# Operand prefetch of the selective scan split by half, and the two inverse square roots moved to ScalarE

A Trainium2 kernel in Tile, reviewed for correctness before it was run.

## The reference

~~~python
import numpy as np
import jax
import jax.numpy as jnp
def _softmax(x, axis=-1):
    return jax.nn.softmax(x, axis=axis)
def _gelu(x):
    return jax.nn.gelu(x, approximate=True)
def _silu(x):
    return jax.nn.silu(x)
def _sigmoid(x):
    return jax.nn.sigmoid(x)
def _layernorm(x, axis=-1, eps=1e-5):
    m = jnp.mean(x, axis=axis, keepdims=True)
    v = jnp.var(x, axis=axis, keepdims=True)
    return (x - m) / jnp.sqrt(v + eps)
def _scatter_add(tgt, idx, src, axis=0):
    return tgt.at[idx].add(src)
def _segment_sum(src, seg, n):
    return jax.ops.segment_sum(src, seg, n)
kernel_name = 'mk_conv_preact_d2_conv_nhwc96_8543c6'
def setup_inputs(seed: int = 0):
    np.random.seed(seed)
    _w = jnp.asarray
    def _rec_inputs():
        import jax
        import jax.numpy as jnp
        _gk = jax.random.key(seed)
        x = -0.0001538 + 1 * jax.random.normal(jax.random.fold_in(_gk, 1), (16, 64, 64, 96), jnp.float32)
        return x
    x = _rec_inputs()
    def _L0_conv_setup():
        import jax, jax.numpy as jnp
        import numpy as np
        UP = 2
        def _rect_1d(N, cutoff, edge_val):
            lo = int(N * cutoff // 2)
            hi = int(N - lo)
            r = np.ones(N, dtype=np.float32)
            r[lo + 1:hi] = 0.0
            if cutoff * N % 2 == 0:
                r[lo] = edge_val
                r[hi] = edge_val
            return r
        def _rect_mask_rfft(N, cutoff, edge_val):
            r = _rect_1d(N, cutoff, edge_val)
            m = r[:, None] * r[None, :]
            return jnp.asarray(m[:, :N // 2 + 1])
        def _upsample_rfft(x):
            B, C, H, W = x.shape
            z = jnp.zeros((B, C, H, UP, W, UP), x.dtype)
            z = z.at[:, :, :, 0, :, 0].set(x)
            xu = z.reshape(B, C, H * UP, W * UP)
            mask = _rect_mask_rfft(W * UP, 1.0 / UP, 1.0)
            xf = jnp.fft.rfft2(xu) * (UP * UP) * mask
            return jnp.fft.irfft2(xf, s=(H * UP, W * UP)).astype(x.dtype)
        def _lpf_rfft(x, cutoff=0.5):
            H, W = (x.shape[-2], x.shape[-1])
            mask = _rect_mask_rfft(W, cutoff, 0.5)
            xf = jnp.fft.rfft2(x) * mask
            return jnp.fft.irfft2(xf, s=(H, W)).astype(x.dtype)
        key = jax.random.key(seed)
        ks = jax.random.split(key, 6)
        B, H, W, dim = (16, 64, 64, 96)
        hidden = 4 * dim
        x = jax.random.normal(ks[0], (B, H, W, dim), jnp.float32)
        W1 = jax.random.normal(ks[1], (hidden, dim), jnp.float32) * 0.02
        b1 = jnp.zeros((hidden,), jnp.float32)
        W2 = jax.random.normal(ks[2], (dim, hidden), jnp.float32) * 0.02
        b2 = jnp.zeros((dim,), jnp.float32)
        init_coef = jnp.asarray([0.0169394634313126, 0.5, 0.3078363963999393], jnp.float32)
        coef = jnp.tile(init_coef[None, :], (hidden, 1))
        return {'x': x, 'W1': W1, 'b1': b1, 'W2': W2, 'b2': b2, 'coef': coef}
    _L0_conv_all = _L0_conv_setup()
    _L0_conv_in = {k: v for k, v in _L0_conv_all.items() if k in ('W1', 'b1', 'W2', 'b2', 'coef', )}
    del _L0_conv_all
    def _L1_conv_setup():
        import jax, jax.numpy as jnp
        import numpy as np
        B_, H_, W_ = (4, 64, 64)
        D_MODEL, D_INNER, N_STATE, R_RANK, K_ = (96, 192, 16, 6, 4)
        EPS = 1e-05
        def silu(v):
            return v * jax.nn.sigmoid(v)
        def selective_scan(u, dts, As, Bs, Cs, Ds, dt_bias):
            delta = jax.nn.softplus(dts + dt_bias[None, :, :, None])
            dT = jnp.moveaxis(delta, -1, 0)
            uT = jnp.moveaxis(u, -1, 0)
            BT = jnp.moveaxis(Bs, -1, 0)
            CT = jnp.moveaxis(Cs, -1, 0)
            h0 = jnp.zeros((u.shape[0], K_, D_INNER, N_STATE), jnp.float32)
            def step(h, inps):
                dt, ut, bt, ct = inps
                h = jnp.exp(dt[..., None] * As[None]) * h + (dt * ut)[..., None] * bt[:, :, None, :]
                y = jnp.einsum('bkdn,bkn->bkd', h, ct)
                return (h, y)
            _, ys = jax.lax.scan(step, h0, (dT, uT, BT, CT))
            ys = jnp.moveaxis(ys, 0, -1)
            return ys + u * Ds[None, :, :, None]
        key = jax.random.key(seed)
        ks = jax.random.split(key, 8)
        d, dm = (D_INNER, D_MODEL)
        A = jnp.tile(jnp.arange(1, N_STATE + 1, dtype=jnp.float32)[None, :], (K_ * d, 1))
        return {'x': jax.random.normal(ks[0], (B_, H_, W_, dm), jnp.float32), 'in_proj_w': jax.random.normal(ks[1], (2 * d, dm), jnp.float32) * 0.02, 'conv_w': jax.random.normal(ks[2], (d, 1, 3, 3), jnp.float32) * 0.1, 'conv_b': jnp.zeros((d,), jnp.float32), 'x_proj_weight': jax.random.normal(ks[3], (K_, R_RANK + 2 * N_STATE, d), jnp.float32) * 0.05, 'dt_projs_weight': jax.random.normal(ks[4], (K_, d, R_RANK), jnp.float32) * 0.1, 'dt_projs_bias': jax.random.normal(ks[5], (K_, d), jnp.float32) * 0.1, 'A_logs': jnp.log(A), 'Ds': jnp.ones((K_ * d,), jnp.float32), 'out_norm_w': jnp.ones((d,), jnp.float32), 'out_norm_b': jnp.zeros((d,), jnp.float32), 'out_proj_w': jax.random.normal(ks[6], (dm, d), jnp.float32) * 0.02}
    _L1_conv_all = _L1_conv_setup()
    _L1_conv_in = {k: v for k, v in _L1_conv_all.items() if k in ('in_proj_w', 'conv_w', 'conv_b', 'x_proj_weight', 'dt_projs_weight', 'dt_projs_bias', 'A_logs', 'Ds', 'out_norm_w', 'out_norm_b', 'out_proj_w', )}
    del _L1_conv_all
    return {
        "x": x,
        "L0_conv_W1": _L0_conv_in["W1"],
        "L0_conv_b1": _L0_conv_in["b1"],
        "L0_conv_W2": _L0_conv_in["W2"],
        "L0_conv_b2": _L0_conv_in["b2"],
        "L0_conv_coef": _L0_conv_in["coef"],
        "L1_conv_in_proj_w": _L1_conv_in["in_proj_w"],
        "L1_conv_conv_w": _L1_conv_in["conv_w"],
        "L1_conv_conv_b": _L1_conv_in["conv_b"],
        "L1_conv_x_proj_weight": _L1_conv_in["x_proj_weight"],
        "L1_conv_dt_projs_weight": _L1_conv_in["dt_projs_weight"],
        "L1_conv_dt_projs_bias": _L1_conv_in["dt_projs_bias"],
        "L1_conv_A_logs": _L1_conv_in["A_logs"],
        "L1_conv_Ds": _L1_conv_in["Ds"],
        "L1_conv_out_norm_w": _L1_conv_in["out_norm_w"],
        "L1_conv_out_norm_b": _L1_conv_in["out_norm_b"],
        "L1_conv_out_proj_w": _L1_conv_in["out_proj_w"],
    }
def reference(x, L0_conv_W1, L0_conv_b1, L0_conv_W2, L0_conv_b2, L0_conv_coef, L1_conv_in_proj_w, L1_conv_conv_w, L1_conv_conv_b, L1_conv_x_proj_weight, L1_conv_dt_projs_weight, L1_conv_dt_projs_bias, L1_conv_A_logs, L1_conv_Ds, L1_conv_out_norm_w, L1_conv_out_norm_b, L1_conv_out_proj_w):
    import jax
    import jax.numpy as jnp
    def _L0_conv_ref(x, W1, b1, W2, b2, coef):
        import jax, jax.numpy as jnp
        import numpy as np
        UP = 2
        def _rect_1d(N, cutoff, edge_val):
            lo = int(N * cutoff // 2)
            hi = int(N - lo)
            r = np.ones(N, dtype=np.float32)
            r[lo + 1:hi] = 0.0
            if cutoff * N % 2 == 0:
                r[lo] = edge_val
                r[hi] = edge_val
            return r
        def _rect_mask_rfft(N, cutoff, edge_val):
            r = _rect_1d(N, cutoff, edge_val)
            m = r[:, None] * r[None, :]
            return jnp.asarray(m[:, :N // 2 + 1])
        def _upsample_rfft(x):
            B, C, H, W = x.shape
            z = jnp.zeros((B, C, H, UP, W, UP), x.dtype)
            z = z.at[:, :, :, 0, :, 0].set(x)
            xu = z.reshape(B, C, H * UP, W * UP)
            mask = _rect_mask_rfft(W * UP, 1.0 / UP, 1.0)
            xf = jnp.fft.rfft2(xu) * (UP * UP) * mask
            return jnp.fft.irfft2(xf, s=(H * UP, W * UP)).astype(x.dtype)
        def _lpf_rfft(x, cutoff=0.5):
            H, W = (x.shape[-2], x.shape[-1])
            mask = _rect_mask_rfft(W, cutoff, 0.5)
            xf = jnp.fft.rfft2(x) * mask
            return jnp.fft.irfft2(xf, s=(H, W)).astype(x.dtype)
        xc = jnp.transpose(x, (0, 3, 1, 2))
        xu = _upsample_rfft(xc)
        h = jnp.transpose(xu, (0, 2, 3, 1))
        h = h @ W1.T + b1
        h = coef[:, 0] + coef[:, 1] * h + coef[:, 2] * (h * h)
        h = h @ W2.T + b2
        hc = jnp.transpose(h, (0, 3, 1, 2))
        hl = _lpf_rfft(hc, cutoff=0.5)
        out = hl[:, :, ::2, ::2]
        return jnp.transpose(out, (0, 2, 3, 1))
    def _L1_conv_ref(x, in_proj_w, conv_w, conv_b, x_proj_weight, dt_projs_weight, dt_projs_bias, A_logs, Ds, out_norm_w, out_norm_b, out_proj_w):
        import jax, jax.numpy as jnp
        import numpy as np
        B_, H_, W_ = (4, 64, 64)
        D_MODEL, D_INNER, N_STATE, R_RANK, K_ = (96, 192, 16, 6, 4)
        EPS = 1e-05
        def silu(v):
            return v * jax.nn.sigmoid(v)
        def selective_scan(u, dts, As, Bs, Cs, Ds, dt_bias):
            delta = jax.nn.softplus(dts + dt_bias[None, :, :, None])
            dT = jnp.moveaxis(delta, -1, 0)
            uT = jnp.moveaxis(u, -1, 0)
            BT = jnp.moveaxis(Bs, -1, 0)
            CT = jnp.moveaxis(Cs, -1, 0)
            h0 = jnp.zeros((u.shape[0], K_, D_INNER, N_STATE), jnp.float32)
            def step(h, inps):
                dt, ut, bt, ct = inps
                h = jnp.exp(dt[..., None] * As[None]) * h + (dt * ut)[..., None] * bt[:, :, None, :]
                y = jnp.einsum('bkdn,bkn->bkd', h, ct)
                return (h, y)
            _, ys = jax.lax.scan(step, h0, (dT, uT, BT, CT))
            ys = jnp.moveaxis(ys, 0, -1)
            return ys + u * Ds[None, :, :, None]
        B, H, W, dm = x.shape
        d, N, R, K = (D_INNER, N_STATE, R_RANK, K_)
        L = H * W
        xz = jnp.einsum('bhwc,pc->bhwp', x, in_proj_w)
        xc, z = (xz[..., :d], xz[..., d:])
        z = silu(z)
        xc = jnp.transpose(xc, (0, 3, 1, 2))
        xc = jax.lax.conv_general_dilated(xc, conv_w, (1, 1), 'SAME', feature_group_count=d, dimension_numbers=('NCHW', 'OIHW', 'NCHW')) + conv_b[None, :, None, None]
        xc = silu(xc)
        x0 = xc.reshape(B, d, L)
        x1 = jnp.transpose(xc, (0, 1, 3, 2)).reshape(B, d, L)
        xs = jnp.stack([x0, x1, x0[..., ::-1], x1[..., ::-1]], axis=1)
        x_dbl = jnp.einsum('bkdl,kcd->bkcl', xs, x_proj_weight)
        dts, Bs, Cs = jnp.split(x_dbl, [R, R + N], axis=2)
        dts = jnp.einsum('bkrl,kdr->bkdl', dts, dt_projs_weight)
        As = -jnp.exp(A_logs).reshape(K, d, N)
        ys = selective_scan(xs, dts, As, Bs, Cs, Ds.reshape(K, d), dt_projs_bias)
        y_wh = (ys[:, 1] + ys[:, 3, :, ::-1]).reshape(B, d, W, H)
        y_wh = jnp.transpose(y_wh, (0, 1, 3, 2)).reshape(B, d, L)
        y = ys[:, 0] + ys[:, 2, :, ::-1] + y_wh
        y = jnp.transpose(y.reshape(B, d, H, W), (0, 2, 3, 1))
        mu = jnp.mean(y, axis=-1, keepdims=True)
        var = jnp.mean((y - mu) ** 2, axis=-1, keepdims=True)
        y = out_norm_w * (y - mu) * jax.lax.rsqrt(var + EPS) + out_norm_b
        y = y * z
        return jnp.einsum('bhwd,cd->bhwc', y, out_proj_w)
    def _gn(v, G=32, eps=1e-5):
        B_, H_, W_, C_ = v.shape
        g = v.reshape(B_, H_, W_, G, C_ // G)
        m = jnp.mean(g, axis=(1, 2, 4), keepdims=True)
        s = jnp.var(g, axis=(1, 2, 4), keepdims=True)
        return ((g - m) / jnp.sqrt(s + eps)).reshape(v.shape)
    def _ln_c(v, eps=1e-6):
        m = jnp.mean(v, axis=-1, keepdims=True)
        s = jnp.var(v, axis=-1, keepdims=True)
        return (v - m) / jnp.sqrt(s + eps)
    def _ln_t(v, eps=1e-5):
        m = jnp.mean(v, axis=-1, keepdims=True)
        s = jnp.var(v, axis=-1, keepdims=True)
        return (v - m) / jnp.sqrt(s + eps)
    def _to_tokens(v):
        B_, H_, W_, C_ = v.shape
        return v.reshape(B_, H_ * W_, C_)
    def _from_tokens(t, like):
        return t.reshape(like.shape)
    x = x + _L0_conv_ref(_gn(x), L0_conv_W1, L0_conv_b1, L0_conv_W2, L0_conv_b2, L0_conv_coef)
    x = x + _L1_conv_ref(_gn(x), L1_conv_in_proj_w, L1_conv_conv_w, L1_conv_conv_b, L1_conv_x_proj_weight, L1_conv_dt_projs_weight, L1_conv_dt_projs_bias, L1_conv_A_logs, L1_conv_Ds, L1_conv_out_norm_w, L1_conv_out_norm_b, L1_conv_out_proj_w)
    return x
~~~

## The kernel before

This version deadlocked:

~~~text
DeadlockException: Deadlock detected!
Tile delta_3752 (needed by I-3753, InstDMACopy from kernel.py::471) is waiting for a slot of tag 'delta' (without tag= or offset=, a tile's tag is its name) of pool 'sc_3' (bufs=3); all of that tag's slots are held by delta_3463, delta_3465, delta_3750.
Tile b_3820 (needed by I-3821, InstTensorTensor from kernel.py::512) is waiting for a slot of tag 'b' (without tag= or offset=, a tile's tag is its name) of pool 'sc_3' (bufs=3); all of that tag's slots are held by b_3758, b_3761, b_3817.
If the tiles on a line above must be live at the same time, raise bufs= for their tag or give some of them another tag.
  line 725, in kernel: with tile.TileContext(nc) as tc:
~~~

~~~python
from contextlib import ExitStack
import numpy as np
import concourse.bass as bass
import concourse.tile as tile
from concourse import mybir
from concourse._compat import with_exitstack
F32 = mybir.dt.float32
AF = mybir.ActivationFunctionType
ALU = mybir.AluOpType
AX = mybir.AxisListType
PSUM = bass.MemoryType.PSUM
C = 96
HW = 64
L = HW * HW
UPS = 2 * HW
HB = 3
DI = 2 * C
NS = 16
ND = 4
RANK = 6
T = 1024
NT = L // T
NQ = 4
QT = T // NQ
TB = 512
GEPS = 1e-5
NEPS = 1e-5
BOTH = "natural_log_exp_and_others"
SLICES = 470
@with_exitstack
def tile_two_blocks(
    ctx: ExitStack, tc: tile.TileContext,
    x, w1, w1t, b1, w2t, b2, coef, inpt, convw, convb, xpt, dtw, alog, dsk, onw, onb, opt,
    up, down, fold, ident, gmask, pmat, bumps, out, xs_d, z_d, x1_d, y_d,
):
    nc = tc.nc
    B = x.shape[0] - 1
    const = ctx.enter_context(tc.tile_pool(name="const", bufs=1))
    dram = ctx.enter_context(tc.tile_pool(name="dram", bufs=2, space=bass.MemoryType.DRAM))
    def load(src, name):
        t = const.tile(list(src.shape), F32, name=name)
        nc.sync.dma_start(out=t, in_=src)
        return t
    w1t_s = load(w1t, "w1t_s")
    b1_s = load(b1, "b1_s")
    up_s = load(up, "up_s")
    down_s = load(down, "down_s")
    ident_s = load(ident, "ident_s")
    gmask_s = load(gmask, "gmask_s")
    bumps_s = load(bumps, "bumps_s")
    convb_s = load(convb, "convb_s")
    xpt_s = load(xpt, "xpt_s")
    dtw_s = load(dtw, "dtw_s")
    fold_s = load(fold, "fold_s")
    a_s = load(alog, "a_s")
    pmat_s = load(pmat, "pmat_s")
    zwt_s = const.tile([C, DI], F32, name="zwt_s")
    nc.sync.dma_start(out=zwt_s, in_=inpt[:, DI:2 * DI])
    one_s = const.tile([128, 1], F32, name="one_s")
    nc.gpsimd.memset(one_s, 1.0)
    mean_s = const.tile([128, 1], F32, name="mean_s")
    nc.gpsimd.memset(mean_s, 1.0 / DI)
    w2c_s = const.tile([128, HB, C], F32, name="w2c_s")
    mt_s = const.tile([C, C], F32, name="mt_s")
    cb_s = const.tile([C, 1], F32, name="cb_s")
    wtap_s = const.tile([C, 9, DI], F32, name="wtap_s")
    pd_s = const.tile([128, 2, DI], F32, name="pd_s")
    ow_s = const.tile([128, 2, C], F32, name="ow_s")
    ob_s = const.tile([128, 2, C], F32, name="ob_s")
    with tc.tile_pool(name="setup", bufs=1) as sp, tc.tile_pool(name="setup_ps", bufs=1, space=PSUM) as spp:
        w1_r = sp.tile([128, HB, C], F32, name="w1_r")
        nc.sync.dma_start(out=w1_r, in_=w1)
        w2_r = sp.tile([128, HB, C], F32, name="w2_r")
        nc.sync.dma_start(out=w2_r, in_=w2t)
        cf = sp.tile([128, HB, 3], F32, name="cf")
        nc.sync.dma_start(out=cf, in_=coef)
        b2_r = sp.tile([C, 1], F32, name="b2_r")
        nc.sync.dma_start(out=b2_r, in_=b2)
        w2c1 = sp.tile([128, HB, C], F32, name="w2c1")
        cv = sp.tile([128, HB], F32, name="cv")
        for j in range(HB):
            nc.vector.tensor_scalar(w2c_s[:, j, :], w2_r[:, j, :], cf[:, j, 2:3], None, ALU.mult)
            nc.vector.tensor_scalar(w2c1[:, j, :], w2_r[:, j, :], cf[:, j, 1:2], None, ALU.mult)
            nc.vector.tensor_scalar(
                cv[:, j:j + 1], b1_s[:, j:j + 1], cf[:, j, 1:2], cf[:, j, 0:1], ALU.mult, ALU.add
            )
        m_ps = spp.tile([C, C], F32, name="m_ps")
        for j in range(HB):
            nc.tensor.matmul(m_ps, lhsT=w1_r[:, j, :], rhs=w2c1[:, j, :], start=(j == 0), stop=(j == HB - 1))
        nc.vector.tensor_copy(mt_s, m_ps)
        cb_ps = spp.tile([C, 1], F32, name="cb_ps")
        for j in range(HB):
            nc.tensor.matmul(cb_ps, lhsT=w2_r[:, j, :], rhs=cv[:, j:j + 1], start=(j == 0), stop=(j == HB - 1))
        nc.vector.tensor_add(cb_s, cb_ps, b2_r)
        inx = sp.tile([C, DI], F32, name="inx")
        nc.sync.dma_start(out=inx, in_=inpt[:, 0:DI])
        cw = sp.tile([C, 9, DI], F32, name="cw")
        nc.sync.dma_start(out=cw, in_=convw.partition_broadcast(C))
        for t in range(9):
            nc.vector.tensor_mul(wtap_s[:, t, :], cw[:, t, :], inx)
        nc.scalar.activation(a_s, a_s, AF.Exp)
        nc.vector.tensor_scalar(a_s, a_s, -1.0, None, ALU.mult)
        dsk_r = sp.tile([128, 2, ND], F32, name="dsk_r")
        nc.sync.dma_start(out=dsk_r, in_=dsk)
        dsum = sp.tile([128, 2], F32, name="dsum")
        nc.vector.tensor_reduce(dsum, dsk_r, AX.X, ALU.add)
        nc.vector.memset(dsum[0:64, 1:2], 1.0)
        on_r = sp.tile([128, 2, 2], F32, name="on_r")
        nc.sync.dma_start(out=on_r[:, :, 0], in_=onw)
        nc.sync.dma_start(out=on_r[:, :, 1], in_=onb)
        op_r = sp.tile([128, 2, C], F32, name="op_r")
        nc.sync.dma_start(out=op_r, in_=opt)
        for i in range(2):
            nc.vector.tensor_scalar(pd_s[:, i, :], pmat_s[:, i, :], dsum[:, i:i + 1], None, ALU.mult)
            nc.vector.tensor_scalar(ow_s[:, i, :], op_r[:, i, :], on_r[:, i, 0:1], None, ALU.mult)
            nc.vector.tensor_scalar(ob_s[:, i, :], op_r[:, i, :], on_r[:, i, 1:2], None, ALU.mult)
        zero = sp.tile([128, L], F32, name="zero")
        nc.vector.memset(zero, 0.0)
        nc.sync.dma_start(out=x1_d[0], in_=zero[0:C, :])
        for v in range(3):
            nc.sync.dma_start(out=xs_d[0, v], in_=zero)
        for h in range(2):
            nc.sync.dma_start(out=z_d[0, C * h:C * h + C], in_=zero[0:C, :])
            for r in range(2):
                nc.sync.dma_start(out=y_d[0, r, C * h:C * h + C], in_=zero[0:C, :])
    b16 = ctx.enter_context(tc.tile_pool(name="b16", bufs=1))
    b24 = ctx.enter_context(tc.tile_pool(name="b24", bufs=1))
    b12 = ctx.enter_context(tc.tile_pool(name="b12", bufs=1))
    b2p = ctx.enter_context(tc.tile_pool(name="b2", bufs=9))
    small = ctx.enter_context(tc.tile_pool(name="small", bufs=2))
    bps = ctx.enter_context(tc.tile_pool(name="b_ps", bufs=2, space=PSUM))
    def bank(shape, name):
        return bps.tile(shape, F32, name=name, tag="bank")
    def piece(shape, name):
        return b2p.tile(shape, F32, name=name, tag="piece")
    def norm(xt):
        s = small.tile([C, 8], F32, name="gs")
        for t in range(8):
            junk = piece([C, TB], "junk")
            nc.scalar.activation(junk, xt[:, TB * t:TB * t + TB], AF.Identity, accum_out=s[:, t:t + 1])
            if t % 2:
                yield
        m_ps = bank([C, 8], "m_ps")
        nc.tensor.matmul(m_ps, lhsT=gmask_s, rhs=s, start=True, stop=True)
        yield
        junk8 = small.tile([C, 8], F32, name="junk8")
        nmean = small.tile([C, 1], F32, name="nmean")
        nc.scalar.activation(junk8, m_ps, AF.Identity, scale=-1.0, accum_out=nmean)
        yield
        s2 = small.tile([C, 8], F32, name="gs2")
        for t in range(8):
            junk = piece([C, TB], "junk")
            nc.scalar.activation(
                junk, xt[:, TB * t:TB * t + TB], AF.Square, bias=nmean, accum_out=s2[:, t:t + 1]
            )
            if t % 2:
                yield
        v_ps = bank([C, 8], "v_ps")
        nc.tensor.matmul(v_ps, lhsT=gmask_s, rhs=s2, start=True, stop=True)
        yield
        var = small.tile([C, 1], F32, name="var")
        nc.scalar.activation(junk8, v_ps, AF.Identity, accum_out=var)
        yield
        rg = small.tile([C, 1], F32, name="rg")
        nc.vector.tensor_scalar(rg, var, GEPS, -0.5, ALU.add, ALU.pow)
        nb = small.tile([C, 1], F32, name="nb")
        nc.vector.tensor_mul(nb, nmean, rg)
        yield
        return rg, nb
    def front(xi, so):
        x_c = x[xi].rearrange("b h c w -> (b c) h w")
        x_h = x[xi].rearrange("b h c w -> (b h) c w")
        xt = b16.tile([C, L], F32, name="xt", tag="b16")
        nc.sync.dma_start(out=xt.rearrange("c (h w) -> c h w", w=HW), in_=x_c)
        for _ in range(4):
            yield
        rg, nb = yield from norm(xt)
        s_d = dram.tile([UPS, C, HW], F32, name="s_d")
        for half in range(2):
            t2 = b24.tile([UPS, HW, C], F32, name="t2", tag="b24")
            for q in range(2):
                p0 = 64 * half + 32 * q
                t1 = b12.tile([HW, 32, C], F32, name="t1", tag="b12")
                for cg in range(3):
                    xr = []
                    for i in range(2):
                        t = piece([128, 8, HW], "xr")
                        for a in range(2):
                            c0 = 48 * a + 16 * cg + 8 * i
                            nc.sync.dma_start(out=t[64 * a:64 * a + 64], in_=x_h[:, c0:c0 + 8, :])
                        xr.append(t)
                    yield
                    yield
                    u_ps = [bank([HW, 16, 32], "u_ps") for _ in range(2)]
                    for k in range(16):
                        for a in range(2):
                            on = slice(64 * a, 64 * a + 64)
                            nc.tensor.matmul(
                                u_ps[a][:, k, :], lhsT=xr[k // 8][on, k % 8, :], rhs=up_s[on, p0:p0 + 32],
                                start=True, stop=True,
                            )
                        if k == 7:
                            yield
                    yield
                    for a in range(2):
                        c0 = 48 * a + 16 * cg
                        nc.scalar.copy(t1[:, :, c0:c0 + 16].rearrange("w p c -> w c p"), u_ps[a])
                        yield
                o_last = None
                for g in range(8):
                    xu_ps = bank([C, 4, UPS], "xu_ps")
                    for p in range(4):
                        nc.tensor.matmul(
                            xu_ps[:, p, :], lhsT=t1[:, 4 * g + p, :], rhs=up_s[0:HW, :], start=True, stop=True
                        )
                    yield
                    xu = piece([C, 4, UPS], "xu")
                    nc.scalar.activation(xu, xu_ps, AF.Identity, scale=rg, bias=nb)
                    if o_last is not None:
                        nc.scalar.copy(*o_last)
                    hsq = []
                    for j in range(HB):
                        h_ps = bank([128, 4 * UPS], "h_ps")
                        nc.tensor.matmul(
                            h_ps, lhsT=w1t_s[:, 128 * j:128 * (j + 1)], rhs=xu.rearrange("c p q -> c (p q)"),
                            start=True, stop=True,
                        )
                        yield
                        hs = piece([128, 4 * UPS], "hsq")
                        nc.scalar.activation(hs, h_ps, AF.Square, bias=b1_s[:, j:j + 1])
                        hsq.append(hs)
                    o_ps = bank([UPS, 4, C], "o_ps")
                    for p in range(4):
                        nc.tensor.matmul(o_ps[:, p, :], lhsT=xu[:, p, :], rhs=mt_s, start=True, stop=False)
                        for j in range(HB):
                            nc.tensor.matmul(
                                o_ps[:, p, :], lhsT=hsq[j][:, UPS * p:UPS * (p + 1)], rhs=w2c_s[:, j, :],
                                start=False, stop=(j == HB - 1),
                            )
                        if p == 1:
                            yield
                    o_last = (t2[:, 32 * q + 4 * g:32 * q + 4 * g + 4, :], o_ps)
                yield
                nc.scalar.copy(*o_last)
            sd = None
            for cg in range(12):
                d_ps = bank([HW, 8, HW], "d_ps")
                for k in range(8):
                    nc.tensor.matmul(
                        d_ps[:, k, :], lhsT=t2[:, :, 8 * cg + k], rhs=down_s, start=True, stop=True
                    )
                if sd is not None:
                    nc.sync.dma_start(out=s_d[64 * half:64 * half + 64, 8 * cg - 8:8 * cg, :], in_=sd)
                yield
                sd = piece([HW, 8, HW], "sd")
                nc.scalar.copy(sd, d_ps)
            yield
            nc.sync.dma_start(out=s_d[64 * half:64 * half + 64, 88:96, :], in_=sd)
        s = b24.tile([UPS, C, HW], F32, name="s", tag="b24")
        nc.sync.dma_start(out=s, in_=s_d)
        x1 = b16.tile([C, L], F32, name="x1", tag="b16")
        nc.sync.dma_start(out=x1.rearrange("c (h w) -> c h w", w=HW), in_=x_c)
        for _ in range(10):
            yield
        x1v = x1.rearrange("c (h w) -> c w h", w=HW)
        for j0 in range(0, HW, 8):
            e_ps = bank([C, 8, HW], "e_ps")
            for j in range(8):
                nc.tensor.matmul(e_ps[:, j, :], lhsT=s[:, :, j0 + j], rhs=down_s, start=True, stop=True)
            yield
            dst = x1v[:, j0:j0 + 8, :]
            nc.vector.scalar_tensor_tensor(dst, e_ps, cb_s, dst, ALU.add, ALU.add)
        yield
        nc.sync.dma_start(out=x1_d[so].rearrange("b c l -> (b c) l"), in_=x1)
        rg, nb = yield from norm(x1)
        xgp = b24.tile([C, HW + 2, HW + 2], F32, name="xgp", tag="b24")
        for edge in (xgp[:, 0, :], xgp[:, HW + 1, :], xgp[:, 1:HW + 1, 0], xgp[:, 1:HW + 1, HW + 1]):
            nc.vector.memset(edge, 0.0)
        for t in range(8):
            nc.scalar.activation(
                xgp[:, 8 * t + 1:8 * t + 9, 1:HW + 1],
                x1[:, TB * t:TB * t + TB].rearrange("c (h w) -> c h w", w=HW), AF.Identity, scale=rg, bias=nb,
            )
            yield
        stores = []
        for i, n in ((0, 128), (1, 64)):
            col = b16.tile([n, L], F32, name="col", tag="b16")
            for t in range(8):
                c_ps = bank([n, 8, HW], "c_ps")
                for tap in range(9):
                    dy, dx = divmod(tap, 3)
                    nc.tensor.matmul(
                        c_ps, lhsT=wtap_s[:, tap, 128 * i:128 * i + n],
                        rhs=xgp[:, 8 * t + dy:8 * t + dy + 8, dx:dx + HW], start=(tap == 0), stop=(tap == 8),
                    )
                    if tap % 3 == 2 and tap < 8:
                        yield
                z_ps = bank([n, 8, HW], "z_ps")
                nc.tensor.matmul(
                    z_ps, lhsT=zwt_s[:, 128 * i:128 * i + n], rhs=xgp[:, 8 * t + 1:8 * t + 9, 1:HW + 1],
                    start=True, stop=True,
                )
                for to, of in stores:
                    nc.sync.dma_start(out=to, in_=of)
                yield
                row, z = piece([n, TB], "row"), piece([n, TB], "z")
                nc.scalar.activation(
                    row, c_ps.rearrange("c h w -> c (h w)"), AF.Silu, bias=convb_s[0:n, i:i + 1]
                )
                nc.scalar.activation(
                    col.rearrange("c (w h) -> c w h", h=HW)[:, :, 8 * t:8 * t + 8],
                    c_ps.rearrange("c h w -> c w h"), AF.Silu, bias=convb_s[0:n, i:i + 1],
                )
                nc.scalar.activation(z, z_ps.rearrange("c h w -> c (h w)"), AF.Silu)
                nc.scalar.preload_act_table_set(BOTH)
                cols = slice(TB * t, TB * t + TB)
                stores = [
                    (xs_d[so, 2 * i, 0:n, cols].rearrange("b c l -> (b c) l"), row),
                    (z_d[so, 128 * i:128 * i + n, cols].rearrange("b c l -> (b c) l"), z),
                ]
            yield
            for to, of in stores:
                nc.sync.dma_start(out=to, in_=of)
            stores = []
            to = xs_d[so, 1, :, :] if i == 0 else xs_d[so, 2, 64:128, :]
            nc.sync.dma_start(out=to.rearrange("b c l -> (b c) l"), in_=col)
    def finish(si, oi):
        ycol = [b24.tile([128, L], F32, name="ycol0", tag="b24"), b16.tile([64, L], F32, name="ycol1", tag="b16")]
        nc.sync.dma_start(out=ycol[0], in_=y_d[si, 1, 0:128, :].rearrange("b c l -> (b c) l"))
        nc.sync.dma_start(out=ycol[1], in_=y_d[si, 1, 128:DI, :].rearrange("b c l -> (b c) l"))
        for _ in range(6):
            yield
        def flat(a):
            return a.rearrange("b c l -> (b c) l")
        for t in range(8):
            cols = slice(TB * t, TB * t + TB)
            y0, u0, yu = piece([128, TB], "y0"), piece([128, TB], "u0"), piece([128, TB], "yu")
            nc.sync.dma_start(out=y0, in_=flat(y_d[si, 0, 0:128, cols]))
            nc.sync.dma_start(out=u0, in_=flat(xs_d[si, 0, :, cols]))
            nc.sync.dma_start(out=yu[0:64], in_=flat(y_d[si, 0, 128:DI, cols]))
            nc.sync.dma_start(out=yu[64:128], in_=flat(xs_d[si, 2, 0:64, cols]))
            yield
            yield
            z0, z1, xt = piece([128, TB], "z0"), piece([64, TB], "z1"), piece([C, TB], "xt")
            nc.sync.dma_start(out=z0, in_=flat(z_d[si, 0:128, cols]))
            nc.sync.dma_start(out=z1, in_=flat(z_d[si, 128:DI, cols]))
            nc.sync.dma_start(out=xt, in_=flat(x1_d[si, :, cols]))
            yc = []
            for ob, n in ((0, 128), (1, 64)):
                oc = slice(128 * ob, 128 * ob + n)
                y_ps = bank([n, 8, HW], "yc")
                for i, (w, of) in enumerate(((pmat_s[:, 0, oc], y0), (pd_s[:, 0, oc], u0), (pd_s[:, 1, oc], yu))):
                    nc.tensor.matmul(
                        y_ps, lhsT=w, rhs=of.rearrange("c (h w) -> c h w", w=HW), start=(i == 0), stop=False
                    )
                yield
                for i in range(2):
                    nc.tensor.matmul(
                        y_ps, lhsT=pmat_s[0:128 if i == 0 else 64, i, oc],
                        rhs=ycol[i].rearrange("c (w h) -> c h w", h=HW)[:, 8 * t:8 * t + 8, :],
                        start=False, stop=(i == 1),
                    )
                yc.append(y_ps.rearrange("c h w -> c (h w)"))
                yield
            sq0, yz0 = piece([128, TB], "sq0"), piece([128, TB], "yz0")
            nc.scalar.activation(sq0, yc[0], AF.Square)
            nc.vector.tensor_mul(yz0, yc[0], z0)
            yield
            sq1, yz1 = piece([64, TB], "sq1"), piece([64, TB], "yz1")
            nc.scalar.activation(sq1, yc[1], AF.Square)
            nc.vector.tensor_mul(yz1, yc[1], z1)
            v_ps = bank([128, 4], "v_ps")
            o_ps = bank([128, 4, C], "o_ps")
            for m in range(4):
                px = slice(128 * m, 128 * m + 128)
                nc.tensor.matmul(v_ps[:, m:m + 1], lhsT=sq0[:, px], rhs=mean_s, start=True, stop=False)
                nc.tensor.matmul(v_ps[:, m:m + 1], lhsT=sq1[:, px], rhs=mean_s[0:64], start=False, stop=True)
            for m in range(2):
                px = slice(128 * m, 128 * m + 128)
                nc.tensor.matmul(o_ps[:, m, :], lhsT=yz0[:, px], rhs=ow_s[:, 0, :], start=True, stop=False)
                nc.tensor.matmul(o_ps[:, m, :], lhsT=yz1[:, px], rhs=ow_s[0:64, 1, :], start=False, stop=True)
            yield
            r = small.tile([128, 4], F32, name="r")
            nc.vector.tensor_scalar(r, v_ps, NEPS, -0.5, ALU.add, ALU.pow)
            for m in range(2, 4):
                px = slice(128 * m, 128 * m + 128)
                nc.tensor.matmul(o_ps[:, m, :], lhsT=yz0[:, px], rhs=ow_s[:, 0, :], start=True, stop=False)
                nc.tensor.matmul(o_ps[:, m, :], lhsT=yz1[:, px], rhs=ow_s[0:64, 1, :], start=False, stop=True)
            yield
            o = piece([128, 4, C], "o")
            for m in range(4):
                nc.scalar.activation(o[:, m, :], o_ps[:, m, :], AF.Identity, scale=r[:, m:m + 1])
            e_ps = bank([128, 4, C], "oe_ps")
            for m in range(4):
                px = slice(128 * m, 128 * m + 128)
                nc.tensor.matmul(e_ps[:, m, :], lhsT=z0[:, px], rhs=ob_s[:, 0, :], start=True, stop=False)
                nc.tensor.matmul(e_ps[:, m, :], lhsT=z1[:, px], rhs=ob_s[0:64, 1, :], start=False, stop=False)
                nc.tensor.matmul(e_ps[:, m, :], lhsT=xt[:, px], rhs=ident_s[0:C, 0:C], start=False, stop=True)
            yield
            nc.vector.tensor_add(o, o, e_ps)
            yield
            nc.sync.dma_start(out=out[oi, cols, :].rearrange("b (m p) c -> (b p) m c", p=128), in_=o)
    blocks = [(0, 0, 0), (0, 2, 0), (2, 0, 0), (2, 2, 1), (1, 0, 1), (1, 2, 1)]
    steps = [(0, lc) for lc in range(NT)] + [(1, lc) for lc in range(NT - 1, -1, -1)]
    def scan(si, background):
        with ExitStack() as es:
            pj = es.enter_context(tc.tile_pool(name="sc_pj", bufs=1))
            up_ = es.enter_context(tc.tile_pool(name="sc_u", bufs=3))
            cp = es.enter_context(tc.tile_pool(name="sc_bc", bufs=5))
            p3 = es.enter_context(tc.tile_pool(name="sc_3", bufs=3))
            p2 = es.enter_context(tc.tile_pool(name="sc_2", bufs=2))
            yp = es.enter_context(tc.tile_pool(name="sc_y", bufs=1))
            stp = es.enter_context(tc.tile_pool(name="sc_st", bufs=2))
            aps = es.enter_context(tc.tile_pool(name="sc_aps", bufs=2, space=PSUM))
            yps = es.enter_context(tc.tile_pool(name="sc_yps", bufs=1, space=PSUM))
            gps = es.enter_context(tc.tile_pool(name="sc_gps", bufs=1, space=PSUM))
            def project(pair, lc, out):
                out["rows"] = rows = dram.tile([2, 2 * NS, T], F32, name="rows")
                out["delta"] = [dram.tile([128, T], F32, name=f"delta_d{v}") for v in range(3)]
                out["dtu"] = [dram.tile([128, T], F32, name=f"dtu_d{v}") for v in range(3)]
                for t in range(0, T, TB):
                    u = []
                    for v in range(3):
                        uv = up_.tile([128, TB], F32, name="u")
                        nc.sync.dma_start(
                            out=uv, in_=xs_d[si, v, :, lc * T + t:lc * T + t + TB].rearrange("b c l -> (b c) l")
                        )
                        u.append(uv)
                    yield
                    yield
                    pp = gps.tile([128, TB], F32, name="pp", tag="g")
                    for v in range(3):
                        nc.tensor.matmul(pp, lhsT=xpt_s[:, pair, v, :], rhs=u[v], start=(v == 0), stop=(v == 2))
                    yield
                    pr = pj.tile([128, TB], F32, name="pr")
                    nc.scalar.activation(pr, pp, AF.Identity, bias=bumps_s)
                    for i, v in enumerate((0, 2, 1)):
                        s = gps.tile([128, TB], F32, name="s", tag="g")
                        nc.tensor.matmul(s, lhsT=dtw_s[:, pair, v, :], rhs=pr, start=True, stop=True)
                        yield
                        if i == 0:
                            for r in range(2):
                                nc.sync.dma_start(
                                    out=rows[r, :, t:t + TB], in_=pr[64 * r:64 * r + 2 * NS, :]
                                )
                        e = pj.tile([128, TB], F32, name="e")
                        d = pj.tile([128, TB], F32, name="d")
                        nc.scalar.activation(e, s, AF.Abs)
                        nc.scalar.activation(e, e, AF.Exp, scale=-1.0)
                        yield
                        nc.scalar.activation(d, e, AF.Ln, bias=one_s)
                        yield
                        nc.vector.scalar_tensor_tensor(d, s, 0.0, d, ALU.max, ALU.add)
                        nc.scalar.activation(s, e, AF.Identity, bias=one_s)
                        yield
                        nc.vector.scalar_tensor_tensor(s, s, -1.0, e, ALU.add, ALU.subtract)
                        nc.vector.tensor_sub(s, d, s)
                        yield
                        dtu = pj.tile([128, TB], F32, name="dtu")
                        delta = pj.tile([128, TB], F32, name="delta")
                        nc.vector.tensor_mul(dtu, s, u[v])
                        nc.scalar.copy(delta, s)
                        nc.sync.dma_start(out=out["delta"][v][:, t:t + TB], in_=delta)
                        nc.sync.dma_start(out=out["dtu"][v][:, t:t + TB], in_=dtu)
            def fetch(ctx, bi):
                v, s0, r = blocks[bi]
                got = []
                for what in ("delta", "dtu"):
                    for e in range(2):
                        t = p3.tile([128, T], F32, name=what)
                        nc.sync.dma_start(
                            out=t, in_=ctx[what][v][32 * (s0 + e):32 * (s0 + e) + 32, :].unsqueeze(0).to_broadcast(
                                [NQ, 32, T]
                            )
                        )
                        got.append(t)
                return got[0:2], got[2:4]
            def fetch_bc(ctx, r, j):
                got = []
                for what in range(2):
                    t = cp.tile([128, T], F32, name="bt" if what == 0 else "ct")
                    first = NS * what + NQ * j
                    nc.sync.dma_start(
                        out=t, in_=ctx["rows"][r, first:first + NQ, :].unsqueeze(1).to_broadcast([NQ, 32, T])
                    )
                    got.append(t)
                return got
            ypart = {}
            def fetch_y0(lc, bi):
                y0 = yp.tile([128, 2 * QT], F32, name="y0")
                nc.sync.dma_start(out=y0, in_=ypart[lc, bi])
                return y0
            units = [(si_, bi, j) for si_ in range(len(steps)) for bi in range(len(blocks)) for j in range(NQ)]
            ctxs = [{} for _ in steps]
            for _ in project(*steps[0], ctxs[0]):
                pass
            bc = {(0, j): fetch_bc(ctxs[0], 0, j) for j in range(NQ)}
            ops = {0: fetch(ctxs[0], 0)}
            y0s, states, ys = {}, [None] * len(blocks), {}
            def group(n, e):
                st, bi, _ = units[n]
                v, s0, r = blocks[bi]
                return 2 * steps[st][0] + r, s0 + e if v < 2 else 4 + e
            das, bs, hcs = {}, {}, {}
            def decay(n, e):
                k, g = group(n, e)
                da = aps.tile([128, T], F32, name="da")
                nc.scalar.activation(da, ops[n // NQ][0][e], AF.Exp, scale=a_s[:, k, g, units[n][2]:units[n][2] + 1])
                das[n, e] = da
            def drive(n, e):
                b = p3.tile([128, T], F32, name="b")
                nc.gpsimd.tensor_mul(b, ops[n // NQ][1][e], bc[blocks[units[n][1]][2], units[n][2]][0])
                bs[n, e] = b
            def recur(n, e, out):
                st, bi, j = units[n]
                pair, lc = steps[st]
                first = st % NT == 0
                da, b = das.pop((n, e)), bs.pop((n, e))
                before = 0.0 if first else states[bi][0][:, e, j:j + 1]
                if pair == 0:
                    nc.vector.tensor_tensor_scan(out, da, b, before, ALU.mult, ALU.add)
                else:
                    nc.vector.tensor_tensor_scan(out[:, ::-1], da[:, ::-1], b[:, ::-1], before, ALU.mult, ALU.add)
            def keep(n, e, h):
                st, bi, j = units[n]
                if st % NT < NT - 1:
                    end = h[:, T - 1:T] if steps[st][0] == 0 else h[:, 0:1]
                    nc.scalar.copy(states[bi][1][:, e, j:j + 1], end)
            def read_out(n):
                st, bi, j = units[n]
                pair, lc = steps[st]
                if j == 0:
                    ys[n // NQ] = yps.tile([128, 2, QT], F32, name="y")
                y = ys[n // NQ]
                if j == 0 and pair == 1:
                    nc.tensor.matmul(
                        y.rearrange("p e t -> p (e t)"), lhsT=ident_s, rhs=y0s.pop((lc, bi)), start=True,
                        stop=False, skip_group_check=True,
                    )
                for e in range(2):
                    hc = hcs.pop((n, e))
                    for q in range(NQ):
                        nc.tensor.matmul(
                            y[32 * q:32 * q + 32, e, :], lhsT=fold_s, rhs=hc[:, QT * q:QT * q + QT],
                            start=(pair == 0 and j == 0 and e == 0), stop=(j == NQ - 1), skip_group_check=True,
                        )
            def store(n):
                st, bi, _ = units[n]
                pair, lc = steps[st]
                v, s0, r = blocks[bi]
                yt = yp.tile([128, 2, QT], F32, name="yt")
                nc.scalar.copy(yt, ys.pop(n // NQ))
                if pair == 0:
                    part = dram.tile([128, 2 * QT], F32, name="part", tag=f"part{lc}_{bi}")
                    ypart[lc, bi] = part
                    nc.sync.dma_start(out=part, in_=yt.rearrange("p e t -> p (e t)"))
                else:
                    for e in range(2):
                        g = s0 + e if v < 2 else 4 + e
                        nc.sync.dma_start(
                            out=y_d[si, r, 32 * g:32 * g + 32, T * lc:T * lc + T].rearrange(
                                "b c (q t) -> b q c t", q=NQ
                            ),
                            in_=yt[:, e, :],
                        )
            for e in range(2):
                drive(0, e)
                decay(0, e)
            gen, bg_n = None, 0
            last = len(units) - 1
            def slot(k):
                nonlocal gen, bg_n
                if gen is not None and next(gen, 0) == 0:
                    gen = None
                while bg_n < SLICES * (2 * k + 1) // (2 * len(units) - 8):
                    bg_n += 1
                    if next(background, 0) == 0:
                        break
            for n, (st, bi, j) in enumerate(units):
                pair, lc = steps[st]
                v, s0, r = blocks[bi]
                m = n // NQ
                if j == 0:
                    if bi == 0 and st + 1 < len(steps):
                        gen = project(*steps[st + 1], ctxs[st + 1])
                    new = stp.tile([128, 2, NQ], F32, name="new", tag=f"st{bi}")
                    states[bi] = (states[bi][1] if states[bi] else None, new)
                if j == 1:
                    if bi + 1 < len(blocks):
                        ops[m + 1] = fetch(ctxs[st], bi + 1)
                    elif n + NQ <= last:
                        if gen is not None:
                            for _ in gen:
                                pass
                            gen = None
                        ops[m + 1] = fetch(ctxs[st + 1], 0)
                    if n + NQ <= last and steps[units[n + NQ - 1][0]][0] == 1:
                        st2, bi2, _ = units[n + NQ - 1]
                        y0s[steps[st2][1], bi2] = fetch_y0(steps[st2][1], bi2)
                if n < last:
                    drive(n + 1, 0)
                h = das[n, 0]
                recur(n, 0, h)
                if n < last:
                    drive(n + 1, 1)
                keep(n, 0, h)
                hc = p2.tile([128, T], F32, name="hc")
                nc.vector.tensor_mul(hc, h, bc[r, j][1])
                hcs[n, 0] = hc
                if n < last:
                    decay(n + 1, 0)
                if n:
                    read_out(n - 1)
                slot(2 * n)
                if n and units[n - 1][2] == NQ - 1:
                    store(n - 1)
                h = p2.tile([128, T], F32, name="h")
                recur(n, 1, h)
                keep(n, 1, h)
                if n < last:
                    decay(n + 1, 1)
                nc.gpsimd.tensor_mul(h, h, bc[r, j][1])
                hcs[n, 1] = h
                slot(2 * n + 1)
                if bi == 2:
                    bc[1, j] = fetch_bc(ctxs[st], 1, j)
                elif bi == len(blocks) - 1 and st + 1 < len(steps):
                    bc[0, j] = fetch_bc(ctxs[st + 1], 0, j)
                ops.pop(m - 1, None)
            read_out(last)
            store(last)
            for _ in background:
                pass
    def both(*gens):
        for g in gens:
            yield from g
    def at(i):
        return bass.ds(i, 1)
    with tc.manual_schedule():
        for _ in front(at(0), at(1)):
            pass
    with tc.For_i(0, B, 1) as i:
        with tc.manual_schedule():
            scan(at(i + 1), both(finish(at(i), at(i)), front(at(i + 1), at(i + 2))))
    with tc.manual_schedule():
        for _ in finish(at(B), at(B)):
            pass
def _low_pass(n, edge):
    r = np.zeros(n)
    lo = n // 4
    r[:lo] = 1.0
    r[n - lo + 1:] = 1.0
    r[lo] = r[n - lo] = edge
    k = np.arange(n)
    return (np.cos(2 * np.pi * (np.outer(k, k) % n) / n) @ r) / n
def _constants():
    p, j = np.arange(UPS)[:, None], np.arange(HW)[None, :]
    up = 2.0 * _low_pass(UPS, 1.0)[(p - 2 * j) % UPS]
    down = _low_pass(UPS, 0.5)[(2 * j - p) % UPS]
    c = np.arange(C)
    p128, c32 = np.arange(128), np.arange(32)
    bumps = np.zeros((128, 1))
    bumps[[2 * NS + RANK, 64 + 2 * NS + RANK]] = 1.0
    made = {
        "up": np.concatenate([up.T, up.T]),
        "down": down,
        "fold": p128[:, None] % 32 == c32[None, :],
        "ident": np.eye(128),
        "gmask": (c[:, None] // 3 == c[None, :] // 3) / (3.0 * L),
        "pmat": _blocks(np.eye(DI) - 1.0 / DI),
        "bumps": bumps,
    }
    return {k: np.ascontiguousarray(v, dtype=np.float32) for k, v in made.items()}
def _blocks(a):
    return np.stack([a[0:128], np.concatenate([a[128:], a[128:]])], axis=1)
def _layout(i):
    xpt = np.zeros((128, 2, 3, 128), np.float32)
    dtw = np.zeros((128, 2, 3, 128), np.float32)
    xw = i["L1_conv_x_proj_weight"]
    for k in range(ND):
        p, o = k // 2, 64 * (k % 2)
        rows = np.concatenate([xw[k, RANK:], xw[k, :RANK]]).T
        xpt[:, p, k % 2, o:o + 2 * NS + RANK] = rows[0:128]
        xpt[o:o + 64, p, 2, o:o + 2 * NS + RANK] = rows[128:]
        steps = np.concatenate([i["L1_conv_dt_projs_weight"][k].T, i["L1_conv_dt_projs_bias"][k][None, :]])
        at = slice(o + 2 * NS, o + 2 * NS + RANK + 1)
        dtw[at, p, k % 2, :] = steps[:, 0:128]
        dtw[at, p, 2, o:o + 64] = steps[:, 128:]
    alog = i["L1_conv_A_logs"].reshape(ND, DI // 32, 32, NQ, NQ).transpose(4, 2, 0, 1, 3)
    w1, w2 = i["L0_conv_W1"], i["L0_conv_W2"]
    x = i["x"].transpose(0, 1, 3, 2)
    laid = {
        "x": np.concatenate([x, x[0:1]]),
        "w1": w1.reshape(HB, 128, C).swapaxes(0, 1),
        "w1t": w1.T,
        "b1": i["L0_conv_b1"].reshape(HB, 128).T,
        "w2t": w2.T.reshape(HB, 128, C).swapaxes(0, 1),
        "b2": i["L0_conv_b2"].reshape(C, 1),
        "coef": i["L0_conv_coef"].reshape(HB, 128, 3).swapaxes(0, 1),
        "inpt": i["L1_conv_in_proj_w"].T,
        "convw": i["L1_conv_conv_w"].reshape(DI, 9).T,
        "convb": _blocks(i["L1_conv_conv_b"]),
        "xpt": xpt,
        "dtw": dtw,
        "alog": alog.reshape(128, ND, DI // 32, NQ),
        "dsk": _blocks(i["L1_conv_Ds"].reshape(ND, DI).T),
        "onw": _blocks(i["L1_conv_out_norm_w"]),
        "onb": _blocks(i["L1_conv_out_norm_b"]),
        "opt": _blocks(i["L1_conv_out_proj_w"].T),
    }
    return {k: np.ascontiguousarray(v) for k, v in laid.items()}
def kernel(**inputs):
    import concourse.bacc as bacc
    from concourse.bass_utils import run_bass_kernel_spmd
    arrays = {**_layout({k: np.asarray(v) for k, v in inputs.items()}), **_constants()}
    B = arrays["x"].shape[0] - 1
    nc = bacc.Bacc("TRN2", target_bir_lowering=False, num_devices=1)
    args = {
        k: nc.dram_tensor(f"in_{k}", a.shape, mybir.dt.from_np(a.dtype), kind="ExternalInput").ap()
        for k, a in arrays.items()
    }
    args["out"] = nc.dram_tensor("out_0", (B + 1, L, C), F32, kind="ExternalOutput").ap()
    for name, shape in (("xs_d", (3, 128, L)), ("z_d", (DI, L)), ("x1_d", (C, L)), ("y_d", (2, DI, L))):
        args[name] = nc.dram_tensor(name, (B + 2,) + shape, F32, kind="Internal").ap()
    with tile.TileContext(nc) as tc:
        tile_two_blocks(tc, **args)
    r = run_bass_kernel_spmd(nc, [{f"in_{k}": a for k, a in arrays.items()}], core_ids=[0])
    y = r.results[0]["out_0"]
    return np.ascontiguousarray(y[1:].reshape(B, HW, HW, C))
~~~

## The change

The scan keeps its broadcast `dtu` and `delta` operands in three-slot rings. The change fetches the next block's first half at `j == 1` and its second half at the end of `j == 2`, when the current block's first half has been used for the last time, so the sync queue no longer waits on a `dtu` or `delta` slot that later work must free. The inverse square roots of both normalisations become Ln followed by Exp(-0.5·) on ScalarE, with epsilon held in constant bias tiles. Both functions sit in the `BOTH` activation set.

~~~diff
--- before.py
+++ after.py
@@ -57,8 +57,12 @@
     zwt_s = const.tile([C, DI], F32, name="zwt_s")
     nc.sync.dma_start(out=zwt_s, in_=inpt[:, DI:2 * DI])
     one_s = const.tile([128, 1], F32, name="one_s")
     nc.gpsimd.memset(one_s, 1.0)
+    eps_g = const.tile([128, 1], F32, name="eps_g")
+    nc.gpsimd.memset(eps_g, GEPS)
+    eps_n = const.tile([128, 1], F32, name="eps_n")
+    nc.gpsimd.memset(eps_n, NEPS)
     mean_s = const.tile([128, 1], F32, name="mean_s")
     nc.gpsimd.memset(mean_s, 1.0 / DI)
     w2c_s = const.tile([128, HB, C], F32, name="w2c_s")
     mt_s = const.tile([C, C], F32, name="mt_s")
@@ -161,9 +165,10 @@
         var = small.tile([C, 1], F32, name="var")
         nc.scalar.activation(junk8, v_ps, AF.Identity, accum_out=var)
         yield
         rg = small.tile([C, 1], F32, name="rg")
-        nc.vector.tensor_scalar(rg, var, GEPS, -0.5, ALU.add, ALU.pow)
+        nc.scalar.activation(var, var, AF.Ln, bias=eps_g[0:C])
+        nc.scalar.activation(rg, var, AF.Exp, scale=-0.5)
         nb = small.tile([C, 1], F32, name="nb")
         nc.vector.tensor_mul(nb, nmean, rg)
         yield
         return rg, nb
@@ -380,9 +385,10 @@
                 nc.tensor.matmul(o_ps[:, m, :], lhsT=yz0[:, px], rhs=ow_s[:, 0, :], start=True, stop=False)
                 nc.tensor.matmul(o_ps[:, m, :], lhsT=yz1[:, px], rhs=ow_s[0:64, 1, :], start=False, stop=True)
             yield
             r = small.tile([128, 4], F32, name="r")
-            nc.vector.tensor_scalar(r, v_ps, NEPS, -0.5, ALU.add, ALU.pow)
+            nc.scalar.activation(r, v_ps, AF.Ln, bias=eps_n)
+            nc.scalar.activation(r, r, AF.Exp, scale=-0.5)
             for m in range(2, 4):
                 px = slice(128 * m, 128 * m + 128)
                 nc.tensor.matmul(o_ps[:, m, :], lhsT=yz0[:, px], rhs=ow_s[:, 0, :], start=True, stop=False)
                 nc.tensor.matmul(o_ps[:, m, :], lhsT=yz1[:, px], rhs=ow_s[0:64, 1, :], start=False, stop=True)
@@ -461,21 +467,20 @@
                         nc.vector.tensor_mul(dtu, s, u[v])
                         nc.scalar.copy(delta, s)
                         nc.sync.dma_start(out=out["delta"][v][:, t:t + TB], in_=delta)
                         nc.sync.dma_start(out=out["dtu"][v][:, t:t + TB], in_=dtu)
-            def fetch(ctx, bi):
+            def fetch(ctx, bi, e):
                 v, s0, r = blocks[bi]
                 got = []
-                for what in ("delta", "dtu"):
-                    for e in range(2):
-                        t = p3.tile([128, T], F32, name=what)
-                        nc.sync.dma_start(
-                            out=t, in_=ctx[what][v][32 * (s0 + e):32 * (s0 + e) + 32, :].unsqueeze(0).to_broadcast(
-                                [NQ, 32, T]
-                            )
+                for what in ("dtu", "delta"):
+                    t = p3.tile([128, T], F32, name=what)
+                    nc.sync.dma_start(
+                        out=t, in_=ctx[what][v][32 * (s0 + e):32 * (s0 + e) + 32, :].unsqueeze(0).to_broadcast(
+                            [NQ, 32, T]
                         )
-                        got.append(t)
-                return got[0:2], got[2:4]
+                    )
+                    got.append(t)
+                return got
             def fetch_bc(ctx, r, j):
                 got = []
                 for what in range(2):
                     t = cp.tile([128, T], F32, name="bt" if what == 0 else "ct")
@@ -494,9 +499,9 @@
             ctxs = [{} for _ in steps]
             for _ in project(*steps[0], ctxs[0]):
                 pass
             bc = {(0, j): fetch_bc(ctxs[0], 0, j) for j in range(NQ)}
-            ops = {0: fetch(ctxs[0], 0)}
+            ops = {(0, e): fetch(ctxs[0], 0, e) for e in range(2)}
             y0s, states, ys = {}, [None] * len(blocks), {}
             def group(n, e):
                 st, bi, _ = units[n]
                 v, s0, r = blocks[bi]
@@ -504,13 +509,13 @@
             das, bs, hcs = {}, {}, {}
             def decay(n, e):
                 k, g = group(n, e)
                 da = aps.tile([128, T], F32, name="da")
-                nc.scalar.activation(da, ops[n // NQ][0][e], AF.Exp, scale=a_s[:, k, g, units[n][2]:units[n][2] + 1])
+                nc.scalar.activation(da, ops[n // NQ, e][1], AF.Exp, scale=a_s[:, k, g, units[n][2]:units[n][2] + 1])
                 das[n, e] = da
             def drive(n, e):
                 b = p3.tile([128, T], F32, name="b")
-                nc.gpsimd.tensor_mul(b, ops[n // NQ][1][e], bc[blocks[units[n][1]][2], units[n][2]][0])
+                nc.gpsimd.tensor_mul(b, ops[n // NQ, e][0], bc[blocks[units[n][1]][2], units[n][2]][0])
                 bs[n, e] = b
             def recur(n, e, out):
                 st, bi, j = units[n]
                 pair, lc = steps[st]
@@ -586,15 +591,19 @@
                     new = stp.tile([128, 2, NQ], F32, name="new", tag=f"st{bi}")
                     states[bi] = (states[bi][1] if states[bi] else None, new)
                 if j == 1:
                     if bi + 1 < len(blocks):
-                        ops[m + 1] = fetch(ctxs[st], bi + 1)
+                        ahead = ctxs[st], bi + 1
                     elif n + NQ <= last:
                         if gen is not None:
                             for _ in gen:
                                 pass
                             gen = None
-                        ops[m + 1] = fetch(ctxs[st + 1], 0)
+                        ahead = ctxs[st + 1], 0
+                    else:
+                        ahead = None
+                    if ahead:
+                        ops[m + 1, 0] = fetch(*ahead, 0)
                     if n + NQ <= last and steps[units[n + NQ - 1][0]][0] == 1:
                         st2, bi2, _ = units[n + NQ - 1]
                         y0s[steps[st2][1], bi2] = fetch_y0(steps[st2][1], bi2)
                 if n < last:
@@ -625,9 +634,10 @@
                 if bi == 2:
                     bc[1, j] = fetch_bc(ctxs[st], 1, j)
                 elif bi == len(blocks) - 1 and st + 1 < len(steps):
                     bc[0, j] = fetch_bc(ctxs[st + 1], 0, j)
-                ops.pop(m - 1, None)
+                if j == 2 and ahead:
+                    ops[m + 1, 1] = fetch(*ahead, 1)
             read_out(last)
             store(last)
             for _ in background:
                 pass
~~~

## The check

The check is the build for the chip, then a run in the instruction-level simulator with its race detector on. The run must end, and the outputs must be finite and agree with the reference within bounds. The ways it can end:

A. it passes
B. a data race: two accesses to the same memory (SBUF, PSUM or DRAM) that nothing orders, a PSUM bank conflict among them
C. a semaphore race: a wait that different increments can meet, or an increment or clear that is not ordered with a wait and can change what the wait sees
D. deadlock or hang: instructions wait on each other for ever, whether the build finds the cycle, the simulator stops, or the run times out
E. NaN or inf turns up in an output or on the way
F. wrong values: finite, but they differ from the reference by more than the check allows
G. a read of memory that was never written or still holds another tile's data, or an access out of bounds
H. the build refuses the kernel: no space, an operand or instruction that the hardware rules do not allow, or a check of the builder such as low-precision accumulation
I. the chip stops the program with an error

## The review, before the run

**Slots of `dtu` and `delta` (3 each).** This is what deadlocked, so it comes first. The tiles are written in the order (m,0), (m,1), (m+1,0), (m+1,1).
- `ops[m + 1, 0] = fetch(*ahead, 0)` at unit 4m+1 needs the slot of (m-1,1). Its last readers are `drive` and `decay` for unit 4m-1, issued in iteration 4m-2, which is earlier.
- `ops[m + 1, 1] = fetch(*ahead, 1)` at the end of unit 4m+2 needs the slot of (m,0). Its last readers are `drive(n + 1, 0)` and `decay(n + 1, 0)` of that same iteration, both above it.
- First use of (m+1,·) is in iteration 4m+3, after both fetches.
- `ahead` is set at every `j == 1` before `j == 2` reads it, and is None only in the last block.

**`b` (3).** `drive(n+1,0)` takes the slot freed by `recur(n-1,1)`. `drive(n+1,1)` takes the one freed by `recur(n,0)`, which stands just above it. The old complaint about `b` followed from the blocked sync queue.

**Least trusted place: `y0` (1 slot).** `fetch_y0` at `j == 1` precedes `read_out(n - 1)`, which reads the old `y0`. The DMA therefore waits on a later instruction. That matmul is the first PE instruction after the fetch. Its input, the old `y0`, and the `y` bank come from earlier code. Nothing it needs sits behind the blocked sync queue, so there is no cycle.

**Other rings.**
- `bt`/`ct` (5): four are live, and each new fetch takes the slot of the previous `j`, whose `drive` and C multiplies are issued. Safe.
- `da` (2), `hc` (2), `h` (2), `yt` (1) and the `st{bi}` states (2): every reuse follows its last reader in program order.
- `piece` (9): `finish` has at most 8 live tiles. `bank` (2): never more than two live, `o_last` included.
- DRAM `rows`, `delta_d*`, `dtu_d*`: `project` for st+2 starts after the last fetch from st.

**Project finishes in time.** It has 2·(3+15)=36 yields, so 37 calls at two slots per unit end in block 4. `fetch_bc(ctxs[st + 1], 0, j)` starts in block 5. Background pacing runs about twice as fast as `SLICES` suggests, but its roughly 463 slices simply end early.

**PSUM.** `da` takes 4 banks, `y` 1, `g` 1 and `bank` 2, which is 8. In `y`, the pair-0 start falls on e=0, j=0 in each quadrant. e=1 then finds clear bits and overwrites, in line with the Trainium skill's PSUM page. Pair 1 opens with the full-bank identity matmul. `v_ps`, `o_ps` and `e_ps` finish each column group before the next starts. ScalarE and VectorE both read `s`, `yc` and `da`, and Tile orders accesses to one bank.

**SBUF.** Constants are about 23.9 KB, the block pools 72.2 KB and the scan pools 115.1 KB. That is about 211.2 KB of about 212,800 bytes, so the two epsilon columns fit with little to spare.

**DRAM between images.** The scan uses slot i+1, `finish` slot i and `front` slot i+2. The loop's back edge orders iterations. Slot 0 is zero-filled, and its output row is dropped.

**New arithmetic.** `eps_g[0:C]` and `eps_n` match the partition counts 96 and 128. `var` and `v_ps` are averaged squares, so Ln sees at least about 1e-5 even for the zero image. exp(-0.5·ln v) equals v^-0.5 within activation error. In-place `var` and `r` are same-engine dependencies that Tile tracks.

**Layouts.**
- `alog`, B and C all use partition 32·state+channel, and `fold` sums over state.
- Groups 4 and 5 serve both halves of `v == 2`.
- The reverse pass walks `lc` downwards and carries `h[:, 0:1]`.
- The D term sums four directions through `pd_s`, with ones on rows 0–63 of block 1.

Chances: A 0.75, B 0.04, C 0.01, D 0.08, E 0.01, F 0.04, G 0.02, H 0.04, I 0.01.

Forecast: A

## The result

The version passed the check.

## Why

**Operand rings, where the earlier try deadlocked.** In the old code one `fetch` at `j == 1` wrote both halves.

- First line of the report. The waiter `delta_3752` comes from line 471, the DMA in `fetch`, at `j == 1`. With three slots in rotation it needs the slot of the current block's first half, `delta_3463` on that reading. The last reader of that tile is `decay(n + 1, 0)` in the `j == 2` trip, later in code. So a sync-queue DMA waited for later work, and every DMA behind it waited too.
- Second line of the report. Numbers run in code order (`delta_3752` goes with I-3753). `fetch` makes two `delta` and then two `dtu` tiles, two numbers each, so 3758 is the next tile. That is `drive(n + 1, 0)` of the `j == 1` trip, and 3761 is its second drive. By the same count 3817 and 3820 are the drives of the `j == 2` trip. `b_3820` needs the slot of `b_3758`, whose reader `recur(n, 0)` stands just before `b_3820`'s drive in code. That recurrence had not run.

The new code removes the first link. `ops[m + 1, 0] = fetch(*ahead, 0)` takes slots last read in the previous block's `j == 2` trip. `ops[m + 1, 1] = fetch(*ahead, 1)` stands at the end of the `j == 2` trip, below `drive(n + 1, 0)` and `decay(n + 1, 0)`. Both waits now point backwards. Placing the second fetch above `decay(n + 1, 0)` would again make its `delta` DMA wait for a later instruction (not run).

**`y0`, one slot.** `fetch_y0` at `j == 1` still waits for a later reader: the identity matmul in `read_out(n - 1)` of the same trip. That matmul is the first PE instruction after the fetch, and its inputs were issued before it. A background matmul placed between them and waiting on a newly queued DMA would have closed a cycle (not run).

**`project` against its readers.** It has 36 yields, so 37 calls at two per unit end in the fifth block. `fetch_bc(ctxs[st + 1], 0, j)` starts in the sixth. A much longer generator would let the `j == 0` load of that block be issued before the rows are stored; at `j == 1` the code drains the generator.

**PSUM.** 4 + 1 + 1 + 2 banks make 8. In `y`, `start=(pair == 0 and j == 0 and e == 0)` opens each 32-partition quadrant once per block in pair 0. The Trainium skill's PSUM page says such a start clears the bits of the whole bank in that quadrant, so e = 1 overwrites. A start on e = 1 as well would clear e = 0's bits, and the next unit's e = 0 matmul would overwrite its sum.

**Inverse square roots.** Ln with the epsilon bias followed by `AF.Exp, scale=-0.5` gives v to the power -0.5. `var` and `v_ps` are averages of squares, so with epsilon the logarithm's argument stays positive, even for the zero-filled slot.

**Space.** The constants, block pools and scan pools add up to about 211,200 bytes, under about 212,800. The build accepted them.

**Not settled.** The report names two tile waits, not the instruction that kept `recur(n, 0)` from running. The change also moved the inverse square roots from VectorE to ScalarE, and neither half was run alone. That the fetch split alone clears the cycle is therefore inferred.

## On a chip

No chip run is shown, so speed and activation-table accuracy on silicon stay open; the Trainium skill's ScalarE page measures `exp` off by up to 165 ULP. The accumulation in `y` also leans on clear and overwrite rules that the PSUM page reports as measured on trn2. The in-place Ln and Exp pairs on `var` and `r` need the dependency waits that Tile generates, since the VectorE page measures stale same-engine reads when no semaphore stands between two VectorE instructions, with a ScalarE accumulator case beside it.

## The review in hindsight

The forecast was right. The deciding step was to write out the ring order "(m,0), (m,1), (m+1,0), (m+1,1)" and to find, for each fetch, the last reader of the slot it takes and whether that reader stands above it. Singling out `y0` was also sound, because it is the one fetch in the scan that still waits for a later instruction, and the review showed why that wait ends.

One sentence claims more than it proves: "The old complaint about `b` followed from the blocked sync queue." No chain from the stuck DMA to `recur(n, 0)` is traced, and the report does not give one. The list of rings also passes over `sc_pj`, with one slot each for `pr`, `e`, `d`, `dtu` and `delta`, and `sc_u`, with three. In those a new write waits for stores or readers that come earlier in code, so the omission did no harm.

## What to carry to other kernels

When prefetch loads go into a ring with fewer slots than two full sets, list the tiles in write order and find the last reader of the slot each load will take. Under `tc.manual_schedule()`, a load placed above that reader blocks every later load on its queue until the reader has run; splitting the prefetch and placing each part below the reader makes that wait one on earlier code. Where a load must still wait for a later instruction, check that neither that instruction, nor anything before it on its engine, nor anything on another engine that these wait for or that stands before it there, needs a DMA, load or store, queued behind the waiter.
